# Attention output path: the transpose out of PSUM, the softmax-sum reciprocal and the per-head normalisation redistributed over ACT, DVE and Pool

A Trainium2 kernel in raw Bass, reviewed for correctness before it was run.

## The reference

~~~python
import numpy as np
import jax
import jax.numpy as jnp
def _softmax(x, axis=-1):
    return jax.nn.softmax(x, axis=axis)
def _gelu(x):
    return jax.nn.gelu(x, approximate=True)
def _silu(x):
    return jax.nn.silu(x)
def _sigmoid(x):
    return jax.nn.sigmoid(x)
def _layernorm(x, axis=-1, eps=1e-05):
    m = jnp.mean(x, axis=axis, keepdims=True)
    v = jnp.var(x, axis=axis, keepdims=True)
    return (x - m) / jnp.sqrt(v + eps)
def _scatter_add(tgt, idx, src, axis=0):
    return tgt.at[idx].add(src)
def _segment_sum(src, seg, n):
    return jax.ops.segment_sum(src, seg, n)
kernel_name = 'mk_seq_postln_d1_jaxref_r4_1a34f2'
def setup_inputs(seed: int=0):
    np.random.seed(seed)
    _w = jnp.asarray
    def _L0_attn_setup():
        import jax, jax.numpy as jnp
        import numpy as np
        B, S, D, H = (2, 512, 256, 16)
        DK = D // H
        THETA = 10000.0
        def _rope_tables(seq_len, d_k, theta):
            pos = jnp.arange(seq_len, dtype=jnp.float32)
            dim = jnp.arange(0, d_k, 2, dtype=jnp.float32)
            inv_freq = 1.0 / theta ** (dim / d_k)
            angle = pos[:, None] * inv_freq[None, :]
            angle = jnp.repeat(angle, 2, axis=-1)
            return (jnp.cos(angle), jnp.sin(angle))
        def _apply_rope(x, cos, sin):
            x1 = x[..., ::2]
            x2 = x[..., 1::2]
            x_perm = jnp.stack([-x2, x1], axis=-1).reshape(x.shape)
            return x * cos + x_perm * sin
        key = jax.random.key(seed)
        ks = jax.random.split(key, 5)
        std = np.sqrt(2.0 / (D + D)).astype(np.float32)
        return {'x': jax.random.normal(ks[0], (B, S, D), dtype=jnp.float32), 'Wq': jax.random.normal(ks[1], (D, D), dtype=jnp.float32) * std, 'Wk': jax.random.normal(ks[2], (D, D), dtype=jnp.float32) * std, 'Wv': jax.random.normal(ks[3], (D, D), dtype=jnp.float32) * std, 'Wo': jax.random.normal(ks[4], (D, D), dtype=jnp.float32) * std}
    _L0_attn_in = _L0_attn_setup()
    def _L0_ffn_setup():
        import jax, jax.numpy as jnp
        import numpy as np
        H = 256
        I = 512
        E = 8
        B, S = (2, 1024)
        EPS = 1e-05
        INIT = 0.02
        def _layernorm(x, w, b):
            mu = jnp.mean(x, axis=-1, keepdims=True)
            var = jnp.mean(jnp.square(x - mu), axis=-1, keepdims=True)
            return (x - mu) * jax.lax.rsqrt(var + EPS) * w + b
        key = jax.random.key(seed)
        ks = jax.random.split(key, 9)
        return {'hidden_states': jax.random.normal(ks[0], (B, S, H), jnp.float32), 'ln_w': jnp.ones((H,), jnp.float32), 'ln_b': jnp.zeros((H,), jnp.float32), 'router_w': jax.random.normal(ks[1], (H, E), jnp.float32) * INIT, 'gate_w': jax.random.normal(ks[2], (E, H, I), jnp.float32) * INIT, 'up_w': jax.random.normal(ks[3], (E, H, I), jnp.float32) * INIT, 'down_w': jax.random.normal(ks[4], (E, I, H), jnp.float32) * INIT, 'sh_gate': jax.random.normal(ks[5], (H, I), jnp.float32) * INIT, 'sh_up': jax.random.normal(ks[6], (H, I), jnp.float32) * INIT, 'sh_down': jax.random.normal(ks[7], (I, H), jnp.float32) * INIT}
    _L0_ffn_in = _L0_ffn_setup()
    _d = {'L0_attn_x': _L0_attn_in['x'], 'L0_attn_Wq': _L0_attn_in['Wq'], 'L0_attn_Wk': _L0_attn_in['Wk'], 'L0_attn_Wv': _L0_attn_in['Wv'], 'L0_attn_Wo': _L0_attn_in['Wo'], 'L0_ffn_ln_w': _L0_ffn_in['ln_w'], 'L0_ffn_ln_b': _L0_ffn_in['ln_b'], 'L0_ffn_router_w': _L0_ffn_in['router_w'], 'L0_ffn_gate_w': _L0_ffn_in['gate_w'], 'L0_ffn_up_w': _L0_ffn_in['up_w'], 'L0_ffn_down_w': _L0_ffn_in['down_w'], 'L0_ffn_sh_gate': _L0_ffn_in['sh_gate'], 'L0_ffn_sh_up': _L0_ffn_in['sh_up'], 'L0_ffn_sh_down': _L0_ffn_in['sh_down']}
    _x0 = _d['L0_attn_x']
    _d['L0_attn_x'] = jax.random.normal(jax.random.fold_in(jax.random.key(seed), 1), (4, 1024, 256), dtype=_x0.dtype)
    del _x0
    return _d
def reference(L0_attn_x, L0_attn_Wq, L0_attn_Wk, L0_attn_Wv, L0_attn_Wo, L0_ffn_ln_w, L0_ffn_ln_b, L0_ffn_router_w, L0_ffn_gate_w, L0_ffn_up_w, L0_ffn_down_w, L0_ffn_sh_gate, L0_ffn_sh_up, L0_ffn_sh_down):
    def _L0_attn_ref(x, Wq, Wk, Wv, Wo):
        import jax, jax.numpy as jnp
        import numpy as np
        B, S, D, H = (2, 512, 256, 16)
        DK = D // H
        THETA = 10000.0
        def _rope_tables(seq_len, d_k, theta):
            pos = jnp.arange(seq_len, dtype=jnp.float32)
            dim = jnp.arange(0, d_k, 2, dtype=jnp.float32)
            inv_freq = 1.0 / theta ** (dim / d_k)
            angle = pos[:, None] * inv_freq[None, :]
            angle = jnp.repeat(angle, 2, axis=-1)
            return (jnp.cos(angle), jnp.sin(angle))
        def _apply_rope(x, cos, sin):
            x1 = x[..., ::2]
            x2 = x[..., 1::2]
            x_perm = jnp.stack([-x2, x1], axis=-1).reshape(x.shape)
            return x * cos + x_perm * sin
        seq_len = x.shape[-2]
        def split_heads(t):
            return t.reshape(*t.shape[:-1], H, DK).swapaxes(-3, -2)
        Q = split_heads(jnp.einsum('bsd,od->bso', x, Wq))
        K = split_heads(jnp.einsum('bsd,od->bso', x, Wk))
        V = split_heads(jnp.einsum('bsd,od->bso', x, Wv))
        cos, sin = _rope_tables(seq_len, DK, THETA)
        Q = _apply_rope(Q, cos, sin)
        K = _apply_rope(K, cos, sin)
        scale = 1.0 / np.sqrt(DK).astype(np.float32)
        logits = jnp.einsum('bhnd,bhmd->bhnm', Q, K) * scale
        causal = jnp.tril(jnp.ones((seq_len, seq_len), dtype=bool))
        logits = jnp.where(causal, logits, -jnp.inf)
        probs = jax.nn.softmax(logits, axis=-1)
        attn = jnp.einsum('bhnm,bhmd->bhnd', probs, V)
        attn = attn.swapaxes(-3, -2).reshape(*x.shape[:-1], D)
        return jnp.einsum('bsd,od->bso', attn, Wo)
    def _L0_ffn_ref(hidden_states, ln_w, ln_b, router_w, gate_w, up_w, down_w, sh_gate, sh_up, sh_down):
        import jax, jax.numpy as jnp
        import numpy as np
        H = 256
        I = 512
        E = 8
        B, S = (2, 1024)
        EPS = 1e-05
        INIT = 0.02
        def _layernorm(x, w, b):
            mu = jnp.mean(x, axis=-1, keepdims=True)
            var = jnp.mean(jnp.square(x - mu), axis=-1, keepdims=True)
            return (x - mu) * jax.lax.rsqrt(var + EPS) * w + b
        b, s, h = hidden_states.shape
        normed = _layernorm(hidden_states, ln_w, ln_b)
        xf = normed.reshape(-1, h)
        logits = xf @ router_w
        top_idx = jnp.argmax(logits, axis=-1)
        top_score = jax.nn.sigmoid(jnp.max(logits, axis=-1))
        def body(acc, ew):
            g, u, d, e = ew
            w = jnp.where(top_idx == e, top_score, 0.0)[:, None]
            xe = xf * w
            hmid = jax.nn.silu(xe @ g) * (xe @ u)
            return (acc + hmid @ d, None)
        routed, _ = jax.lax.scan(body, jnp.zeros_like(xf), (gate_w, up_w, down_w, jnp.arange(E)))
        shared = jax.nn.silu(xf @ sh_gate) * (xf @ sh_up) @ sh_down
        moe_out = (routed + shared).reshape(b, s, h)
        return hidden_states + moe_out
    x = L0_attn_x
    x = _layernorm(x + _L0_attn_ref(x, L0_attn_Wq, L0_attn_Wk, L0_attn_Wv, L0_attn_Wo), axis=-1)
    x = _layernorm(x + _L0_ffn_ref(x, L0_ffn_ln_w, L0_ffn_ln_b, L0_ffn_router_w, L0_ffn_gate_w, L0_ffn_up_w, L0_ffn_down_w, L0_ffn_sh_gate, L0_ffn_sh_up, L0_ffn_sh_down), axis=-1)
    return x
_drawn_inputs = setup_inputs
def setup_inputs(seed=0):
    import zlib
    import numpy as np
    out = dict(_drawn_inputs(seed))
    spreads = {'L0_ffn_ln_w': (1.0, 0.6), 'L0_ffn_ln_b': (0.0, 0.8)}
    factors = {'L0_ffn_router_w': 8.0,
     'L0_ffn_gate_w': 8.0,
     'L0_ffn_up_w': 8.0,
     'L0_ffn_down_w': 8.0,
     'L0_ffn_sh_gate': 4.632,
     'L0_ffn_sh_up': 4.541,
     'L0_ffn_sh_down': 4.569}
    for name, (base, spread) in spreads.items():
        noise = np.random.default_rng([zlib.crc32(name.encode()), seed]).standard_normal(out[name].shape)
        drawn = base * np.exp(spread * noise) if base else spread * noise
        out[name] = jnp.asarray(drawn.astype(out[name].dtype))
    for name, factor in factors.items():
        out[name] = (out[name] * factor).astype(out[name].dtype)
    return out
~~~

## The kernel before

This version passed the check below.

Parts that the change does not touch are left out, as marked.

~~~python
from contextlib import ExitStack
import itertools
import concourse.bass as bass
from concourse import mybir
import numpy as np
F32 = mybir.dt.float32
BF16 = mybir.dt.bfloat16
I32 = mybir.dt.int32
ALU = mybir.AluOpType
ACT = mybir.ActivationFunctionType
X = mybir.AxisListType.X
P = 128
BATCH, SEQ, D = 4, 1024, 256
HEADS = 16
DK = D // HEADS
TOKENS = BATCH * SEQ
DC = D // P
BLOCK = 512
BT = BLOCK // P
BLOCKS = TOKENS // BLOCK
TILES = TOKENS // P
SEQ_TILES = SEQ // P
GROUP = 4
GROUPS = HEADS // GROUP
UNITS = BATCH * GROUPS
GD = GROUP * DK
THETA = 10000.0
EPS = 1e-5
NEG = -3.0e38
PARTS = 3
K_PART = [0, 0, 1, 1, 0, 2]
Q_PART = [0, 1, 0, 1, 2, 0]
ROWS = DK * len(K_PART)
ROWS_MAX = ROWS + PARTS
EXPERTS = 8
INNER = 512
IC = INNER // P
REGION = TOKENS + P
HALF = P // 2
SPLITS = 5
FULLS = 31
LISTED = FULLS + SPLITS - 1
SLOTS = FULLS + SPLITS
SPLIT_FROM = 16
RECORD = D + 16
SQUARE = 32
def wait(eng, semaphore, value):
    if not isinstance(value, int) or value > 0:
        eng.wait_ge(semaphore, value)
def stand(eng, marker):
    eng.sem_inc(marker, 1)
class Bufs:
    def __init__(self, nc, ctx):
        self.nc, self.ctx = nc, ctx
    def sb(self, name, shape, dtype=F32):
        return self.ctx.enter_context(self.nc.sbuf_tensor(name, shape, dtype))
    def ps(self, name, shape, dtype=F32):
        return self.ctx.enter_context(self.nc.psum_tensor(name, shape, dtype))
    def sem(self, name):
        return self.ctx.enter_context(self.nc.semaphore(name))
class Unit:
    RING = 3
    def __init__(self, i, slot, turn):
        self.i, self.slot, self.turn = i, slot, turn
    def ahead(self, k):
        return Unit(self.i + k, (self.slot + k) % self.RING, self.turn + (self.slot + k) // self.RING)
    def exists(self):
        return not isinstance(self.i, int) or self.i < UNITS
    @staticmethod
    def number(i):
        return Unit(i, i % Unit.RING, i // Unit.RING)
def each_unit(step):
    for i in range(UNITS):
        step(Unit.number(i))
OWN_STEPS = 8
# ... lines 76 to 111 left out
class Maxima:
    BANKS = 3
# ... lines 114 to 142 left out
    def load(self, sp, u, which):
        for n in which:
# ... lines 145 to 147 left out
            sp.dma_start(stack[e * DK:(e + 1) * DK, u.slot].rearrange("d h t -> d (h t)"),
                         src[u.i, part[e]].rearrange("(d h) t -> d (h t)", h=GROUP)).then_inc(self.loaded[u.slot], 16)
    def send_neg(self, sp, u):
        if not u.exists():
# ... lines 152 to 157 left out
    def bank_free(self, pe, kind, u, n):
# ... lines 159 to 166 left out
        else:
            pe.wait_ge(self.normed, 2 * u + n + 1)
    def find_max(self, pe, u, which):
        if not u.exists():
            return
        nc = self.nc
        for n in which:
            h0, heads, t, chunk, keys = self.pieces[n]
            if n == 0:
                pe.wait_ge(self.loaded[u.slot], 16 * self.STACK_DMAS * (u.turn + 1))
            self.bank_free(pe, "piece", u.i, n)
            for k in range(heads):
# ... lines 179 to 202 left out
    def reduce(self, dve, u, which):
# ... lines 204 to 206 left out
        for n in which:
# ... lines 208 to 211 left out
            if chunk == t // BT and heads == 1:
                wait(dve, self.piece_reduced, self.PIECES * u.i + n - 3)
                stand(dve, self.dve_stood)
                nc.vector.tensor_tensor_reduce(
                    self.masked_out[:, n % 6, :keys], self.bank("piece", u.i, n)[:, :keys],
                    self.mask_wide[:, BLOCK - keys:], 1.0, NEG, ALU.add, ALU.max,
                    self.maxima[:, u.slot, chunk, h0:h0 + 1, t]).then_inc(self.piece_reduced, 1)
                continue
            nc.vector.tensor_reduce(self.maxima[:, u.slot, chunk, h0:h0 + heads, t],
# ... lines 221 to 258 left out
def project(nc, io, keep, scratch):
    v_all, m, qk_ps = keep["v_all"], keep["maxima"], keep["qk_ps"]
    first, second = Unit.number(0), Unit.number(1)
    PAIRS = 2 * BLOCKS
    RING = 4
    LATE = 8
# ... lines 265 to 268 left out
    with ExitStack() as ctx:
# ... lines 270 to 299 left out
        def _(sp):
# ... lines 301 to 325 left out
            for k in range(PAIRS):
                store(k)
                if k == 3:
                    for r in range(RING):
                        sp.wait_ge(stored[r], 16 * GROUPS)
                for n in stacks_after[k]:
                    m.load(sp, second if n >= m.STACK_DMAS else first, [n % m.STACK_DMAS])
# ... lines 333 to 335 left out
            for r in range(RING):
                sp.wait_ge(stored[r], 16 * GROUPS * PAIRS // RING)
        @block.tensor
        def _(pe):
# ... lines 340 to 398 left out
        def _(act):
            def high(k):
                act.wait_ge(rot_ready, k + 1)
                wait(act, stored[k % RING], 16 * GROUPS * (k // RING))
                nc.scalar.copy(parts[:, k % RING, 0], rot[:, k % 2]).then_inc(high_ready, 1)
            def mid(k):
                act.wait_ge(rest_ready, k + 1)
                nc.scalar.copy(parts[:, k % RING, 1], rest[:, k % 2]).then_inc(mid_ready, 1)
            def keep_v(k):
                i, half = k // 2, k % 2
# ... lines 409 to 411 left out
                nc.scalar.copy(dst.rearrange("p g t e -> p t g e"),
                               v_ps[:, k % 2].rearrange("p t (g e) -> p t g e", g=GROUPS)).then_inc(v_kept, 1)
            for k in range(PAIRS):
                high(k)
# ... lines 416 to 427 left out
        def _(dve):
            def turn(k):
# ... lines 430 to 435 left out
                wait(dve, rot_ready, k)
                nc.vector.tensor_tensor(sined_ps[:], qk_ps[:, k % 2], sin, ALU.mult).then_inc(qk_read, 1)
            def add(k):
                dve.wait_ge(qk_read, k + 1)
# ... lines 440 to 481 left out
def rope_tables():
# ... lines 483 to 486 left out
    cos, sin = np.cos(angle)[pair], np.sin(angle)[pair]
    scale = np.float32(DK ** -0.5)
    both = np.stack([cos * scale, sin * scale, cos, sin], axis=1).astype(np.float32)
    return np.ascontiguousarray(both.reshape(P, 4, 2, BLOCK).transpose(0, 2, 1, 3))
def rope_order():
    return [(g * GROUP + h) * DK + 2 * j + e
            for e in range(2) for g in range(GROUPS) for j in range(DK // 2) for h in range(GROUP)]
class Front:
    RANKS = P
    QUAD = 32
    VEC_STEPS = 17
    CONSTS = 15
    def __init__(self, nc, io, keep, scratch, b):
# ... lines 500 to 503 left out
        self.sh_up = b.sb("sh_up_sb", [P, DC, INNER])
        self.router = b.sb("router_sb", [P, DC, self.QUAD])
        self.logits = b.sb("logits", [P, BT, self.QUAD])
        self.ln_w = b.sb("ln_w_sb", [P, D])
        self.ln_b = b.sb("ln_b_sb", [P, D])
        self.res = b.sb("res", [P, 2, BT, D])
        self.heads = b.sb("heads_in", [P, 2, DC, BLOCK])
        self.heads_t = b.sb("heads_t", [P, DC, BLOCK])
        self.heads_out = b.sb("heads_out", [P, 2, BLOCK // SQUARE, DK])
        self.out_sb = b.sb("out_sb", [P, BLOCK])
        self.out_t = b.sb("out_t", [P, BLOCK])
        self.recip = b.sb("recip", [P, 2, BLOCK // SQUARE])
        self.out_copied, self.out_turned, self.recip_done = b.sem("out_copied"), b.sem("out_turned"), b.sem("recip_done")
        self.normed = keep["maxima"].normed
        self.heads_stored = [b.sem("heads_stored0"), b.sem("heads_stored1")]
        self.x1 = b.sb("x1", [P, 2, BT, D])
        self.xf = b.sb("xf", [P, BT, D])
        self.xf_t = b.sb("xf_t", [P, 2, DC, BLOCK])
        self.row = b.sb("row", [P, 2, BT, D])
        self.stats = b.sb("stats", [P, BT, 6])
        self.moments = b.sb("moments", [P, BT, 2])
        self.var_eps = b.sb("var_eps", [P, BT])
        self.rstd = b.sb("rstd", [P, BT])
        self.minus_half = b.sb("minus_half", [P, BT])
        self.top = b.sb("top", [P, BT])
        self.score = b.sb("score", [P, 2, BT])
        self.is_top = b.sb("is_top", [P, BT, EXPERTS])
        self.candidate = b.sb("candidate", [P, BT, EXPERTS])
        self.number = b.sb("number", [P, BT, EXPERTS])
        self.number_i = b.sb("number_i", [P, BT, EXPERTS], I32)
        self.first = b.sb("first", [P, BT])
# ... lines 535 to 557 left out
        self.routed, self.chosen_made, self.ranked, self.placed = (
            b.sem("routed"), b.sem("chosen_made"), b.sem("ranked"), b.sem("placed"))
        self.moments_made, self.rstd_made = b.sem("moments_made"), b.sem("rstd_made")
        self.pool_step = b.sem("pool_step")
        self.top_made, self.tanh_made, self.score_made, self.row_made, self.token_used = (
            b.sem("top_made"), b.sem("tanh_made"), b.sem("score_made"), b.sem("row_made"), b.sem("token_used"))
        self.rows_scattered = [b.sem("rows_scattered0"), b.sem("rows_scattered1")]
        self.sums_scattered = [b.sem("sums_scattered0"), b.sem("sums_scattered1")]
        self.front_step, self.up_done, self.added = b.sem("front_step"), b.sem("up_done"), b.sem("added")
        self.row_tails_set, self.sum_tails_set = b.sem("row_tails_set"), b.sem("sum_tails_set")
        self.dve_stood, self.pool_stood = b.sem("dve_stood"), b.sem("pool_stood")
        self.front_ps = self.route_ps = None
    def turn_out(self, dve, u, c):
        if u.i < 0:
            return
        k = 2 * u.i + c
        dve.wait_ge(self.out_copied, k + 1)
        wait(dve, self.normed, k)
        self.nc.vector.transpose(self.out_t[:], self.out_sb[:]).then_inc(self.out_turned, 1)
    def normalise(self, dve, u, c):
        if u.i < 0:
            return
        nc = self.nc
        k = 2 * u.i + c
        dve.wait_ge(self.out_turned, k + 1)
        wait(dve, self.heads_stored[c], 16 * GROUP * u.i)
        rows = self.out_t[:].rearrange("p (b e) -> p b e", e=SQUARE)
        nc.vector.reciprocal(self.recip[:, c], rows[:, :, DK]).then_inc(self.recip_done, 1)
        dve.wait_ge(self.recip_done, k + 1)
        nc.vector.tensor_tensor(self.heads_out[:, c], rows[:, :, :DK],
                                self.recip[:, c].unsqueeze(2).to_broadcast([P, BLOCK // SQUARE, DK]),
                                ALU.mult).then_inc(self.normed, 1)
    def store_heads(self, sp, u, c):
        if u.i < 0:
            return
        sp.wait_ge(self.normed, 2 * u.i + c + 1)
        rows = self.scratch["heads"][u.i, c].rearrange("(b i) (h d) -> h i b d", i=SQUARE, h=GROUP)
        for h in range(GROUP):
            sp.dma_start(rows[h], self.heads_out[SQUARE * h:SQUARE * (h + 1), c]).then_inc(self.heads_stored[c], 16)
    def load(self, sp, i, batch, odd):
        wait(sp, self.xf_made, i - 1)
        wait(sp, self.heads_turned, i - 1)
        sp.dma_start(self.res[:, odd], self.x_blocks[i]).then_inc(self.res_in[odd], 16)
        for g in range(GROUPS):
            for half in range(GD // SQUARE):
                c, a = divmod(g * GD + half * SQUARE, P)
                sp.dma_start(self.heads[a:a + SQUARE, odd, c].rearrange("i (b j) -> i b j", j=SQUARE),
                             self.scratch["heads"][batch * GROUPS + g, odd].rearrange(
                                 "(b i) (k j) -> k i b j", i=SQUARE, j=SQUARE)[half]).then_inc(self.heads_in[odd], 16)
    def times_wo(self, pe, i, batch, odd, tiles=range(BT)):
# ... lines 608 to 645 left out
    def turn_heads(self, dve, i, batch, odd):
        dve.wait_ge(self.heads_in[odd], 16 * GROUPS * GD // SQUARE * (batch + 1))
        wait(dve, self.wo_done, i)
        self.nc.vector.transpose(self.heads_t[:].rearrange("p c n -> p (c n)"),
                                 self.heads[:, odd].rearrange("p c n -> p (c n)")).then_inc(self.heads_turned, 1)
    def keep_xf(self, act, copy, i, batch, odd):
        act.wait_ge(self.xf_turned, i + 1)
        wait(act, self.up_done, BT * (i - 1))
        copy(self.xf_t[:, odd], self.front_ps[:]).then_inc(self.xf_t_kept, 1)
    def make_tanh(self, act, i, batch, odd):
        nc = self.nc
# ... lines 657 to 731 left out
    def make_score(self, dve, i, batch, odd):
        nc = self.nc
        dve.wait_ge(self.tanh_made, i + 1)
        wait(dve, self.row_made, i)
        nc.vector.tensor_scalar(self.score[:, 1], self.score[:, 0], 0.5, 0.5, ALU.mult, ALU.add).then_inc(self.score_made, 1)
    def find_place(self, dve, i, batch, odd):
        nc = self.nc
# ... lines 739 to 763 left out
    def make_consts(self, pool):
# ... lines 765 to 779 left out
        nc.gpsimd.tensor_copy(self.tail_row[:, D:D + 1], self.tail_token_i[:]).then_inc(self.const_step, 1)
        nc.gpsimd.tensor_copy(self.number[:], self.number_i[:]).then_inc(self.const_step, 1)
        nc.gpsimd.affine_select(out=self.before[:], in_=self.before[:], compare_op=ALU.is_gt, fill=0.0, base=0,
                                pattern=[[1, P]], channel_multiplier=-1).then_inc(self.const_step, 1)
        pool.wait_ge(self.const_step, self.CONSTS)
    def fill_tails(self, sp):
        sp.wait_ge(self.const_step, self.CONSTS)
        for e in range(EXPERTS):
            first = slice(e * REGION, e * REGION + P)
            sp.dma_start(self.scratch["rows"][first], self.tail_row[:, :D]).then_inc(self.row_tails_set, 16)
            sp.dma_start(self.scratch["sums"][first], self.tail_row[:]).then_inc(self.sum_tails_set, 16)
    def start_vector(self, dve):
# ... lines 792 to 799 left out
                                    ALU.add).then_inc(self.vec_const, 1)
        dve.wait_ge(self.vec_const, 4)
    def load_small(self, sp):
        io = self.io
        sp.wait_ge(self.const_step, self.CONSTS)
        sp.dma_start(self.router[:, :, :EXPERTS], io["router_w"].rearrange("(c p) n -> p c n", p=P)).then_inc(self.small_in, 16)
        sp.dma_start(self.ln_w[:], io["ln_w"].partition_broadcast(P)).then_inc(self.small_in, 16)
        sp.dma_start(self.ln_b[:], io["ln_b"].partition_broadcast(P)).then_inc(self.small_in, 16)
    def load_shared(self, sp, tile, name):
        sp.dma_start(tile[:], self.io[name].rearrange("(c p) n -> p c n", p=P)).then_inc(self.ffn_in, 16)
def attend(nc, io, keep, scratch):
    ident, v_all, m, f = keep["ident"], keep["v_all"], keep["maxima"], keep["front"]
    heads_stored, out_copied, out_turned = f.heads_stored, f.out_copied, f.out_turned
    OPEN = {"turn_heads": (UNITS - 2, 8), "times_wo": (UNITS - 2, 9), "norm": (UNITS - 1, 0), "scale": (UNITS - 1, 3),
            "turn_xf": (UNITS - 1, 7), "route": (UNITS - 1, 9)}
    RING = Unit.RING
    steps, places = m.steps, m.places
    STEPS = len(steps)
    DIAGONAL = [s for s, (c, mt, _) in enumerate(steps) if mt >= BT * c]
    k_stack, q_stack, normed = m.k_stack, m.q_stack, m.normed
    with ExitStack() as ctx:
        b = Bufs(nc, ctx)
        probs = b.sb("probs", [P, RING, GROUP, BLOCK])
        v_ones = b.sb("v_ones", [P, RING, SEQ_TILES, GROUP, 2 * DK])
        scores_ps = b.ps("scores_ps", [P, 2, 2, BLOCK])
        out_ps = b.ps("out_ps", [P, BLOCK])
        v_filled, v_grouped = b.sem("v_filled"), b.sem("v_grouped")
        scores_done, exp_done, masked = b.sem("scores_done"), b.sem("exp_done"), b.sem("masked")
        pv_done = b.sem("pv_done")
        pool_stood = m.pool_stood
        f.front_ps, f.route_ps = m.max_ps[:, :DC], m.max_ps[:, 0]
        block = ctx.enter_context(nc.Block(no_gpsimd_drain=True))
        @block.sync
        def _(sp):
            def load(u):
                if not u.exists():
                    return
                wait(sp, scores_done, 2 * STEPS * (u.i - 2))
                m.load(sp, u, range(m.STACK_DMAS))
            def step(u):
                load(u.ahead(2))
                if u.i == GROUPS:
                    f.load_small(sp)
                if u.i == GROUPS + 1:
                    f.load_shared(sp, f.sh_gate, "sh_gate")
                if u.i == GROUPS + 2:
                    f.load_shared(sp, f.sh_up, "sh_up")
                if u.i in (GROUPS + 4, GROUPS + 6):
                    for c in range(2):
                        sp.wait_ge(heads_stored[c], 16 * GROUP * GROUPS)
                    odd = (u.i - GROUPS - 4) // 2
                    f.load(sp, odd, 0, odd)
                f.store_heads(sp, u.ahead(-1), 1)
                f.store_heads(sp, u, 0)
                m.send_neg(sp, u.ahead(1))
                if u.i == GROUPS + 8:
                    f.fill_tails(sp)
            each_unit(step)
        @block.tensor
        def _(pe):
            def score(u, s, pair):
                c, mt, n0 = steps[s]
                if s == 0 and pair == 0:
                    pe.wait_ge(m.neg_loaded, 16 * PARTS * (u.i + 1))
                wait(pe, exp_done, 2 * (STEPS * u.i + s) + pair - 1)
                for k in range(2):
                    h = 2 * pair + k
                    last = nc.tensor.matmul(scores_ps[:, pair, k, n0:],
                                            k_stack[:ROWS_MAX, u.slot, h, mt * P:(mt + 1) * P],
                                            q_stack[:ROWS_MAX, u.slot, h, c * BLOCK + n0:(c + 1) * BLOCK],
                                            start=True, stop=True)
                last.then_inc(scores_done, 1)
            def times_v(u, s):
                if isinstance(u.i, int) and u.i < 0:
                    return
                c, mt, n0 = steps[s]
                if s == 0:
                    pe.wait_ge(v_grouped, u.i + 1)
                if mt == 0:
                    wait(pe, out_copied, 2 * u.i + c)
                if s in DIAGONAL:
                    pe.wait_ge(masked, len(DIAGONAL) * u.i + DIAGONAL.index(s) + 1)
                else:
                    pe.wait_ge(exp_done, 2 * (STEPS * u.i + s) + 2)
                last_of_chunk = s + 1 == STEPS or steps[s + 1][0] != c
                for h in range(GROUP):
                    last = nc.tensor.matmul(out_ps[32 * h:32 * h + 32, n0:], v_ones[:, u.slot, mt, h],
                                            probs[:, s % RING, h, n0:], start=(mt == 0), stop=last_of_chunk)
                last.then_inc(pv_done, 1)
            def step(u):
                for s in range(STEPS):
                    behind = u if s else u.ahead(-1)
                    ahead = u.ahead(1) if s < OWN_STEPS else u.ahead(2)
                    if (u.i, s) == OPEN["times_wo"]:
                        pe.wait_ge(m.piece_reduced, m.PIECES * UNITS)
                    if (u.i, s) == OPEN["turn_xf"]:
                        f.turn_xf(pe, 0, 0, 0)
                    if (u.i, s) == OPEN["route"]:
                        f.route(pe, 0, 0, 0)
                    score(u, s, 0)
                    m.find_max(pe, ahead, places[3 * s])
                    if s == 9:
                        m.turn_max(pe, u.ahead(1))
                    score(u, s, 1)
                    m.find_max(pe, ahead, places[3 * s + 1])
                    if (u.i, s) == OPEN["times_wo"]:
                        f.times_wo(pe, 0, 0, 0, range(BT // 2))
                    if (u.i, s) == (OPEN["times_wo"][0], OPEN["times_wo"][1] + 1):
                        f.times_wo(pe, 0, 0, 0, range(BT // 2, BT))
                    times_v(behind, (s - 1) % STEPS)
                    m.find_max(pe, ahead, places[3 * s + 2])
            pe.wait_ge(m.k_ones, 1)
            each_unit(step)
            f.count_ranks(pe, 0, 0, 0)
            times_v(Unit.number(UNITS - 1), STEPS - 1)
        @block.scalar
        def _(act):
            def exp(u, s):
                c, mt, n0 = steps[s]
                wait(act, pv_done, STEPS * u.i + s - 2)
                for pair in range(2):
                    act.wait_ge(scores_done, 2 * (STEPS * u.i + s) + pair + 1)
                    nc.scalar.activation(probs[:, s % RING, 2 * pair:2 * pair + 2, n0:],
                                         scores_ps[:, pair, :, n0:], ACT.Exp).then_inc(exp_done, 1)
            def copy_out(u, c):
                if isinstance(u.i, int) and u.i < 0:
                    return
                act.wait_ge(pv_done, STEPS * u.i + (BT if c == 0 else STEPS))
                wait(act, out_turned, 2 * u.i + c)
                nc.scalar.copy(f.out_sb[:], out_ps[:]).then_inc(out_copied, 1)
            def step(u):
                for s in range(STEPS):
                    if s == 1:
                        copy_out(u.ahead(-1), 1)
                    if s == 5:
                        copy_out(u, 0)
                    if s == 9:
                        m.negate(act, u.ahead(1))
                    exp(u, s)
            each_unit(step)
            copy_out(Unit.number(UNITS - 1), 1)
        @block.vector
        def _(dve):
            def step(u):
                for s in range(STEPS):
                    if s == 2:
                        f.turn_out(dve, u.ahead(-1), 1)
                    if s == 4:
                        f.normalise(dve, u.ahead(-1), 1)
                    if s == 6:
                        f.turn_out(dve, u, 0)
                    if s == 7:
                        f.normalise(dve, u, 0)
                    if s == OWN_STEPS:
                        m.combine(dve, u.ahead(1))
                    if (u.i, s) == OPEN["turn_heads"]:
                        f.start_vector(dve)
                        f.turn_heads(dve, 0, 0, 0)
                    if (u.i, s) == (OPEN["times_wo"][0], OPEN["times_wo"][1] + 1):
                        f.add_heads(dve, 0, 0, 0)
                    if (u.i, s) == OPEN["norm"]:
                        f.norm_first(dve, 0, 0, 0)
                    if (u.i, s) == OPEN["scale"]:
                        f.scale_second(dve, 0, 0, 0)
                        f.shift_second(dve, 0, 0, 0)
                    if (u.i, s) == OPEN["turn_xf"]:
                        f.keep_xf(dve, nc.vector.tensor_copy, 0, 0, 0)
                    if (u.i, s) == OPEN["route"]:
                        f.choose(dve, 0, 0, 0)
                    for slot in range(3 * s, 3 * s + 3):
                        m.reduce(dve, u.ahead(1) if s < OWN_STEPS else u.ahead(2), places[slot])
            m.reduce(dve, Unit.number(1), range(m.EARLY - 2, m.EARLY))
            each_unit(step)
            f.find_place(dve, 0, 0, 0)
        @block.gpsimd
        def _(pool):
            for r in range(RING):
                nc.gpsimd.memset(v_ones[:, r], 1.0).then_inc(v_filled, 1)
            def group_v(u):
                if not u.exists():
                    return
                wait(pool, pv_done, STEPS * (u.i - 2))
                pool.wait_ge(v_filled, min(u.i + 1, RING))
                stand(pool, pool_stood)
                nc.gpsimd.tensor_copy(v_ones[:, u.slot, :, :, :DK],
                                      v_all[:, u.i].rearrange("p t (h d) -> p t h d", h=GROUP)).then_inc(v_grouped, 1)
            def drop_later_keys(u, s):
                c, mt, n0 = steps[s]
                pool.wait_ge(exp_done, 2 * (STEPS * u.i + s) + 2)
                stand(pool, pool_stood)
                tile = probs[:, s % RING, :, n0:n0 + P]
                nc.gpsimd.affine_select(out=tile, in_=tile, compare_op=ALU.is_ge, fill=0.0, base=0,
                                        pattern=[[0, GROUP], [1, P]], channel_multiplier=-1).then_inc(masked, 1)
            def step(u):
                for s in range(STEPS):
                    if s in DIAGONAL:
                        drop_later_keys(u, s)
                    if s == 8:
                        group_v(u.ahead(1))
                    if s == 9:
                        m.split_neg(pool, u.ahead(1))
                        if u.i == 0:
                            pool.wait_ge(m.neg_split, 4 * 2)
                            f.make_consts(pool)
                    if (u.i, s) == OPEN["norm"]:
                        f.make_rstd(pool, 0, 0)
                    if (u.i, s) == OPEN["scale"]:
                        f.make_rstd(pool, 0, 1)
            group_v(Unit.number(0))
            each_unit(step)
def by_batch(eng, step):
# ... lines 1011 to 1014 left out
def feed(nc, io, keep, scratch, out):
    ident, wo_t, gate_w, up_w, down_w = keep["ident"], keep["wo_t"], keep["gate"], keep["up"], keep["down"]
    f = keep["front"]
    ROW_RING, SUM_RING = 4, 3
# ... lines 1019 to 1027 left out
    with ExitStack() as ctx:
# ... lines 1029 to 1115 left out
        def _(sp):
            sp.dma_start(sh_down[:], io["sh_down"].rearrange("(c p) n -> p c n", p=P)).then_inc(down_in, 16)
            sp.wait_ge(f.heads_stored[0], 16 * GROUP * (UNITS - 1))
            sp.wait_ge(f.heads_stored[1], 16 * GROUP * (UNITS - 1))
            def step(batch):
                if not (isinstance(batch, int) and batch == 0):
# ... lines 1122 to 1124 left out
                if isinstance(batch, int) and batch == 0:
                    f.store_heads(sp, Unit.number(UNITS - 1), 1)
                    sp.wait_ge(f.heads_stored[0], 16 * GROUP * UNITS)
                    sp.wait_ge(f.heads_stored[1], 16 * GROUP * UNITS)
            by_batch(sp, step)
            def load_rows(j):
# ... lines 1131 to 1328 left out
        def _(act):
# ... lines 1330 to 1333 left out
            def copy_gate(j):
# ... lines 1335 to 1337 left out
                if is_split(j):
                    act.wait_ge(halves_made, 1)
                    for h in range(2):
                        k = 2 * (j - SPLIT_FROM) + h
                        e = act.value_load(half_owner_i[0:1, k:k + 1], min_val=0, max_val=EXPERTS - 1)
                        stand(act, act_stood)
                        nc.scalar.copy(gate_now[:, h], gate_w[:, e]).then_inc(gate_copied, 1)
                    return
                w = full_of(j)
                e = act.value_load(owner_i[0:1, w:w + 1], min_val=0, max_val=EXPERTS - 1)
                stand(act, act_stood)
                nc.scalar.copy(gate_now[:, w % 2], gate_w[:, e]).then_inc(gate_copied, 1)
            def keep_split(j):
                if not is_split(j):
                    return
                act.wait_ge(split_turned, j - SPLIT_FROM + 1)
                nc.scalar.copy(silu[:, j % 2], front_ps[:, 0]).then_inc(split_kept, 1)
            def copy_down(j):
                if not is_split(j):
# ... lines 1357 to 1362 left out
                stand(act, act_stood)
                nc.scalar.copy(down_now[:, 0], down_w[:, e]).then_inc(down_copied[0], 1)
            def load_weights(e):
                for name in ("gate", "up"):
# ... lines 1367 to 1406 left out
        def _(dve):
            def times_up(i, t):
# ... lines 1409 to 1413 left out
                else:
                    wait(dve, down_done, BT * i)
                    out = shared_t[:, t]
                nc.vector.tensor_tensor(out, silu[:, t % 2], up_ps[:, t % 2], ALU.mult).then_inc(hidden_made, 1)
            def add_shared(i, t, odd, batch):
                dve.wait_ge(down_done, BT * i + t + 1)
# ... lines 1420 to 1423 left out
                nc.vector.scalar_tensor_tensor(total[:, odd, t, :D], x1[:, odd, t], 2.0, block_down(i, t),
                                               ALU.mult, ALU.add).then_inc(added, 1)
            def turn_rows(j):
                if j >= SLOTS:
                    return
                dve.wait_ge(rows_in[j % ROW_RING], 16 * rows_loads(j))
                if j >= 2:
                    dve.wait_ge(up_done, TILES + j - 1)
                nc.vector.transpose(rows_t[:, j % 2], rows[:, j % ROW_RING]).then_inc(rows_turned, 1)
            def copy_up(j):
                if j >= SLOTS:
# ... lines 1435 to 1567 left out
            def step(batch):
                last = isinstance(batch, int) and batch == BATCH - 1
                block_step(2 * batch, 0, batch, batch, None if last else batch + 1)
                if last:
# ... lines 1572 to 1574 left out
                    copy_up(0)
                block_step(2 * batch + 1, 1, batch, *[None if last else batch + 1] * 2)
            def add_sum(j):
                dve.wait_ge(down_done, TILES + j + 1)
# ... lines 1579 to 1588 left out
                nc.vector.bn_stats(slot_stats[:], final[:, j % 2]).then_inc(slot_stats_made, 1)
                dve.wait_ge(slot_stats_made, j + 1)
                stand(dve, dve_stood)
                nc.vector.bn_aggr(slot_moments[:, j % 2], slot_stats[:]).then_inc(slot_moments_made, 1)
            def normalise(j):
                dve.wait_ge(slot_rstd_made, j + 1)
                dve.wait_ge(slot_moments_made, j + 1)
                nc.vector.tensor_scalar(final[:, j % 2], final[:, j % 2], slot_moments[:, j % 2, 0:1],
                                        slot_rstd[:, j % 2:j % 2 + 1], ALU.subtract, ALU.mult).then_inc(final_made, 1)
            dve.wait_ge(total_zeroed, 1)
            f.make_score(dve, 0, 0, 0)
            f.turn_heads(dve, 1, 0, 1)
            f.turn_out(dve, Unit.number(UNITS - 1), 1)
            f.normalise(dve, Unit.number(UNITS - 1), 1)
            by_batch(dve, step)
            for j in range(SLOTS):
                turn_rows(j + 2)
                if j + 1 < SLOTS:
                    times_up(BLOCKS, j + 1)
                if j >= 1:
                    normalise(j - 1)
                copy_up(j + 2)
                copy_down(j + 1)
                add_sum(j)
                make_halves(j - 2)
            normalise(SLOTS - 1)
        @block.gpsimd
        def _(pool):
            def scatter_rows(i, odd):
                pool.wait_ge(placed, i + 1)
                pool.wait_ge(row_made, i + 1)
                stand(pool, pool_stood)
                for t in range(BT):
                    nc.gpsimd.indirect_dma_start(
                        scratch["rows"], bass.IndirectOffsetOnAxis(place_i[:, odd, t:t + 1], 0),
                        row[:, odd, t], None).then_inc(rows_scattered[odd], 16)
            def scatter_sums(i, odd, tiles=range(BT)):
                pool.wait_ge(token_used, i + 1)
                for t in tiles:
                    pool.wait_ge(added, BT * i + t + 1)
                    stand(pool, pool_stood)
                    nc.gpsimd.indirect_dma_start(
                        scratch["sums"], bass.IndirectOffsetOnAxis(place_i[:, odd, t:t + 1], 0),
                        total[:, odd, t], None).then_inc(sums_scattered[odd], 16)
            def front(i, odd):
                f.make_rstd(pool, i, 0)
                f.make_rstd(pool, i, 1)
                if not isinstance(i, int) or i >= 2:
                    scatter_sums(i - 2, odd)
                if isinstance(i, int) and i == BLOCKS - 1:
                    scatter_sums(i - 1, 1 - odd, range(BT - 1))
                scatter_rows(i, odd)
            def step(batch):
                front(2 * batch + 1, 1)
                if not (isinstance(batch, int) and batch == BATCH - 1):
                    front(2 * batch + 2, 0)
            def make_slot_rstd(j):
# ... lines 1646 to 1650 left out
                pool.wait_ge(slot_var_made, j + 1)
                nc.gpsimd.tensor_tensor(slot_rstd[:, j % 2:j % 2 + 1], slot_var[:], minus_half[:, 0:1],
                                        ALU.pow).then_inc(slot_rstd_made, 1)
            def scatter_out(j):
                pool.wait_ge(final_made, j + 1)
                pool.wait_ge(targets_made, j + 1)
                if j >= 1:
                    pool.wait_ge(out_stored[(j - 1) % 2], 16 * ((j - 1) // 2 + 1))
                nc.gpsimd.indirect_dma_start(
                    out, bass.IndirectOffsetOnAxis(target_i[:, j % 2:j % 2 + 1], 0),
                    final[:, j % 2], None).then_inc(out_stored[j % 2], 16)
            nc.gpsimd.memset(total[:, :, :, D:], 0.0).then_inc(total_zeroed, 1)
            pool.wait_ge(row_tails_set, 16 * EXPERTS)
            pool.wait_ge(sum_tails_set, 16 * EXPERTS)
            scatter_rows(0, 0)
            by_batch(pool, step)
            scatter_sums(BLOCKS - 2, 0, range(BT - 1, BT))
            scatter_sums(BLOCKS - 1, 1)
            for j in range(SLOTS):
                if j >= 1:
                    scatter_out(j - 1)
                make_slot_rstd(j)
            scatter_out(SLOTS - 1)
            pool.wait_ge(out_stored[0], 16 * ((SLOTS + 1) // 2))
            pool.wait_ge(out_stored[1], 16 * (SLOTS // 2))
def layer(nc, io, out):
    scratch = {
        "qk": [nc.dram_tensor(f"{n}_parts", [UNITS, PARTS, GD, SEQ], BF16).ap() for n in "qk"],
        "heads": nc.dram_tensor("heads_rows", [UNITS, 2, BLOCK, GD], F32).ap(),
        "rows": nc.dram_tensor("expert_rows", [EXPERTS * REGION, D], F32).ap(),
        "sums": nc.dram_tensor("expert_sums", [EXPERTS * REGION, RECORD], F32).ap(),
# ... lines 1682 to 1705 left out
_INPUTS = {
# ... lines 1707 to 1711 left out
def kernel(**inputs):
# ... lines 1713 to 1725 left out
    io = {name: nc.dram_tensor(f"in_{name}", a.shape, mybir.dt.from_np(a.dtype), kind="ExternalInput").ap()
          for name, a in arrays.items()}
    out = nc.dram_tensor("out", [TOKENS + P, D], F32, kind="ExternalOutput").ap()
# ... lines 1729 to 1732 left out
~~~

## The change

The scalar engine no longer copies the finished attention output from PSUM to SBUF. DVE transposes straight out of `out_ps` into one of two SBUF buffers, chosen by chunk, and then takes the reciprocal of the softmax sums. The broadcast multiply moves to Pool, so ACT is left to its exponentials and DVE to its maxima. The last chunk's transpose now ends the attention block, and its reciprocal and multiply open the feed block.

~~~diff
--- before.py
+++ after.py
@@ -512,9 +512,9 @@
         self.heads_out = b.sb("heads_out", [P, 2, BLOCK // SQUARE, DK])
         self.out_sb = b.sb("out_sb", [P, BLOCK])
         self.out_t = b.sb("out_t", [P, BLOCK])
         self.recip = b.sb("recip", [P, 2, BLOCK // SQUARE])
-        self.out_copied, self.out_turned, self.recip_done = b.sem("out_copied"), b.sem("out_turned"), b.sem("recip_done")
+        self.out_turned, self.recip_done, self.pool_stood_n = b.sem("out_turned"), b.sem("recip_done"), b.sem("pool_stood_n")
         self.normed = keep["maxima"].normed
         self.heads_stored = [b.sem("heads_stored0"), b.sem("heads_stored1")]
         self.x1 = b.sb("x1", [P, 2, BT, D])
         self.xf = b.sb("xf", [P, BT, D])
@@ -566,28 +566,33 @@
         self.front_step, self.up_done, self.added = b.sem("front_step"), b.sem("up_done"), b.sem("added")
         self.row_tails_set, self.sum_tails_set = b.sem("row_tails_set"), b.sem("sum_tails_set")
         self.dve_stood, self.pool_stood = b.sem("dve_stood"), b.sem("pool_stood")
         self.front_ps = self.route_ps = None
-    def turn_out(self, dve, u, c):
+    def turned(self, c):
+        return (self.out_t if c else self.out_sb)[:]
+    def turn_out(self, dve, out_ps, pv_done, u, c):
         if u.i < 0:
             return
         k = 2 * u.i + c
-        dve.wait_ge(self.out_copied, k + 1)
-        wait(dve, self.normed, k)
-        self.nc.vector.transpose(self.out_t[:], self.out_sb[:]).then_inc(self.out_turned, 1)
-    def normalise(self, dve, u, c):
+        dve.wait_ge(pv_done, (BT + SEQ_TILES) * u.i + (BT + SEQ_TILES if c else BT))
+        wait(dve, self.normed, k - 1)
+        self.nc.vector.transpose(self.turned(c), out_ps[:]).then_inc(self.out_turned, 1)
+    def invert_sums(self, dve, u, c):
         if u.i < 0:
             return
-        nc = self.nc
-        k = 2 * u.i + c
-        dve.wait_ge(self.out_turned, k + 1)
-        wait(dve, self.heads_stored[c], 16 * GROUP * u.i)
-        rows = self.out_t[:].rearrange("p (b e) -> p b e", e=SQUARE)
-        nc.vector.reciprocal(self.recip[:, c], rows[:, :, DK]).then_inc(self.recip_done, 1)
-        dve.wait_ge(self.recip_done, k + 1)
-        nc.vector.tensor_tensor(self.heads_out[:, c], rows[:, :, :DK],
-                                self.recip[:, c].unsqueeze(2).to_broadcast([P, BLOCK // SQUARE, DK]),
-                                ALU.mult).then_inc(self.normed, 1)
+        dve.wait_ge(self.out_turned, 2 * u.i + c + 1)
+        rows = self.turned(c).rearrange("p (b e) -> p b e", e=SQUARE)
+        self.nc.vector.reciprocal(self.recip[:, c], rows[:, :, DK]).then_inc(self.recip_done, 1)
+    def normalise(self, pool, u, c):
+        if u.i < 0:
+            return
+        pool.wait_ge(self.recip_done, 2 * u.i + c + 1)
+        wait(pool, self.heads_stored[c], 16 * GROUP * u.i)
+        stand(pool, self.pool_stood_n)
+        rows = self.turned(c).rearrange("p (b e) -> p b e", e=SQUARE)
+        self.nc.gpsimd.tensor_tensor(self.heads_out[:, c], rows[:, :, :DK],
+                                     self.recip[:, c].unsqueeze(2).to_broadcast([P, BLOCK // SQUARE, DK]),
+                                     ALU.mult).then_inc(self.normed, 1)
     def store_heads(self, sp, u, c):
         if u.i < 0:
             return
         sp.wait_ge(self.normed, 2 * u.i + c + 1)
@@ -808,9 +813,9 @@
     def load_shared(self, sp, tile, name):
         sp.dma_start(tile[:], self.io[name].rearrange("(c p) n -> p c n", p=P)).then_inc(self.ffn_in, 16)
 def attend(nc, io, keep, scratch):
     ident, v_all, m, f = keep["ident"], keep["v_all"], keep["maxima"], keep["front"]
-    heads_stored, out_copied, out_turned = f.heads_stored, f.out_copied, f.out_turned
+    out_turned = f.out_turned
     OPEN = {"turn_heads": (UNITS - 2, 8), "times_wo": (UNITS - 2, 9), "norm": (UNITS - 1, 0), "scale": (UNITS - 1, 3),
             "turn_xf": (UNITS - 1, 7), "route": (UNITS - 1, 9)}
     RING = Unit.RING
     steps, places = m.steps, m.places
@@ -845,9 +850,9 @@
                 if u.i == GROUPS + 2:
                     f.load_shared(sp, f.sh_up, "sh_up")
                 if u.i in (GROUPS + 4, GROUPS + 6):
                     for c in range(2):
-                        sp.wait_ge(heads_stored[c], 16 * GROUP * GROUPS)
+                        sp.wait_ge(f.heads_stored[c], 16 * GROUP * GROUPS)
                     odd = (u.i - GROUPS - 4) // 2
                     f.load(sp, odd, 0, odd)
                 f.store_heads(sp, u.ahead(-1), 1)
                 f.store_heads(sp, u, 0)
@@ -875,9 +880,9 @@
                 c, mt, n0 = steps[s]
                 if s == 0:
                     pe.wait_ge(v_grouped, u.i + 1)
                 if mt == 0:
-                    wait(pe, out_copied, 2 * u.i + c)
+                    wait(pe, out_turned, 2 * u.i + c)
                 if s in DIAGONAL:
                     pe.wait_ge(masked, len(DIAGONAL) * u.i + DIAGONAL.index(s) + 1)
                 else:
                     pe.wait_ge(exp_done, 2 * (STEPS * u.i + s) + 2)
@@ -920,37 +925,18 @@
                 for pair in range(2):
                     act.wait_ge(scores_done, 2 * (STEPS * u.i + s) + pair + 1)
                     nc.scalar.activation(probs[:, s % RING, 2 * pair:2 * pair + 2, n0:],
                                          scores_ps[:, pair, :, n0:], ACT.Exp).then_inc(exp_done, 1)
-            def copy_out(u, c):
-                if isinstance(u.i, int) and u.i < 0:
-                    return
-                act.wait_ge(pv_done, STEPS * u.i + (BT if c == 0 else STEPS))
-                wait(act, out_turned, 2 * u.i + c)
-                nc.scalar.copy(f.out_sb[:], out_ps[:]).then_inc(out_copied, 1)
             def step(u):
                 for s in range(STEPS):
-                    if s == 1:
-                        copy_out(u.ahead(-1), 1)
-                    if s == 5:
-                        copy_out(u, 0)
                     if s == 9:
                         m.negate(act, u.ahead(1))
                     exp(u, s)
             each_unit(step)
-            copy_out(Unit.number(UNITS - 1), 1)
         @block.vector
         def _(dve):
             def step(u):
                 for s in range(STEPS):
-                    if s == 2:
-                        f.turn_out(dve, u.ahead(-1), 1)
-                    if s == 4:
-                        f.normalise(dve, u.ahead(-1), 1)
-                    if s == 6:
-                        f.turn_out(dve, u, 0)
-                    if s == 7:
-                        f.normalise(dve, u, 0)
                     if s == OWN_STEPS:
                         m.combine(dve, u.ahead(1))
                     if (u.i, s) == OPEN["turn_heads"]:
                         f.start_vector(dve)
@@ -966,12 +952,21 @@
                         f.keep_xf(dve, nc.vector.tensor_copy, 0, 0, 0)
                     if (u.i, s) == OPEN["route"]:
                         f.choose(dve, 0, 0, 0)
                     for slot in range(3 * s, 3 * s + 3):
+                        if slot == 2:
+                            f.turn_out(dve, out_ps, pv_done, u.ahead(-1), 1)
+                        if slot == 5:
+                            f.invert_sums(dve, u.ahead(-1), 1)
+                        if slot == 14:
+                            f.turn_out(dve, out_ps, pv_done, u, 0)
+                        if slot == 16:
+                            f.invert_sums(dve, u, 0)
                         m.reduce(dve, u.ahead(1) if s < OWN_STEPS else u.ahead(2), places[slot])
             m.reduce(dve, Unit.number(1), range(m.EARLY - 2, m.EARLY))
             each_unit(step)
             f.find_place(dve, 0, 0, 0)
+            f.turn_out(dve, out_ps, pv_done, Unit.number(UNITS - 1), 1)
         @block.gpsimd
         def _(pool):
             for r in range(RING):
                 nc.gpsimd.memset(v_ones[:, r], 1.0).then_inc(v_filled, 1)
@@ -993,8 +988,12 @@
             def step(u):
                 for s in range(STEPS):
                     if s in DIAGONAL:
                         drop_later_keys(u, s)
+                    if s == 2:
+                        f.normalise(pool, u.ahead(-1), 1)
+                    if s == 8:
+                        f.normalise(pool, u, 0)
                     if s == 8:
                         group_v(u.ahead(1))
                     if s == 9:
                         m.split_neg(pool, u.ahead(1))
@@ -1597,10 +1596,9 @@
                                         slot_rstd[:, j % 2:j % 2 + 1], ALU.subtract, ALU.mult).then_inc(final_made, 1)
             dve.wait_ge(total_zeroed, 1)
             f.make_score(dve, 0, 0, 0)
             f.turn_heads(dve, 1, 0, 1)
-            f.turn_out(dve, Unit.number(UNITS - 1), 1)
-            f.normalise(dve, Unit.number(UNITS - 1), 1)
+            f.invert_sums(dve, Unit.number(UNITS - 1), 1)
             by_batch(dve, step)
             for j in range(SLOTS):
                 turn_rows(j + 2)
                 if j + 1 < SLOTS:
@@ -1659,8 +1657,9 @@
                 nc.gpsimd.indirect_dma_start(
                     out, bass.IndirectOffsetOnAxis(target_i[:, j % 2:j % 2 + 1], 0),
                     final[:, j % 2], None).then_inc(out_stored[j % 2], 16)
             nc.gpsimd.memset(total[:, :, :, D:], 0.0).then_inc(total_zeroed, 1)
+            f.normalise(pool, Unit.number(UNITS - 1), 1)
             pool.wait_ge(row_tails_set, 16 * EXPERTS)
             pool.wait_ge(sum_tails_set, 16 * EXPERTS)
             scatter_rows(0, 0)
             by_batch(pool, step)
~~~

## The check

The check is the build for the chip, then a run in the instruction-level simulator with its race detector on. The run must end, and the outputs must be finite and agree with the reference within bounds. The ways it can end:

A. it passes
B. a data race: two accesses to the same memory (SBUF, PSUM or DRAM) that nothing orders, a PSUM bank conflict among them
C. a semaphore race: a wait that different increments can meet, or an increment or clear that is not ordered with a wait and can change what the wait sees
D. deadlock or hang: instructions wait on each other for ever, whether the build finds the cycle, the simulator stops, or the run times out
E. NaN or inf turns up in an output or on the way
F. wrong values: finite, but they differ from the reference by more than the check allows
G. a read of memory that was never written or still holds another tile's data, or an access out of bounds
H. the build refuses the kernel: no space, an operand or instruction that the hardware rules do not allow, or a check of the builder such as low-precision accumulation
I. the chip stops the program with an error

## The review, before the run

**`out_ps`, one bank.**
- PE writes it and DVE's transpose reads it. STEPS is 12 (4 + 8).
- The transpose waits `pv_done` >= 12u+4 for chunk 0 and 12u+12 for chunk 1. These are the counts after `times_v(u,3)` and `times_v(u,11)`.
- PE reopens the bank only after `wait(pe, out_turned, 2 * u.i + c)`, so every earlier transpose has finished. ACT no longer touches the bank.
- All four quadrants and 512 columns are written: mt = 0 has n0 = 0 and covers the full width.
- A VectorE read of fp32 PSUM is allowed, and this transpose has only one tensor input.

**`out_sb` / `out_t`.**
- Chunk 0 uses one buffer and chunk 1 the other, so transpose k overwrites the data of k-2.
- `wait(self.normed, k - 1)` means multiplies 0..k-2 are done. Pool's read of k-2 is therefore finished. DVE's own reciprocal of k-2 is also finished, because Pool waited on `recip_done` first.

**`recip[:, c]`.**
- DVE writes it after its own `out_turned` wait, and Pool reads it after `recip_done` >= 2u+c+1.
- The next write to the same half follows a transpose that already waited for Pool's earlier multiply.
- `recip_done` also covers the transposed rows for Pool, since DVE waited on `out_turned` before issuing the reciprocal.

**`heads_out[:, c]`.**
- Pool waits `heads_stored[c]` >= 64u, which is four DMAs of 16 for each earlier unit. SP waits `normed`.
- No two units' stores of one chunk are in flight together, so the count cannot be met by a mixture.

**Order inside a unit.**
- At PE s=0, `times_v(u-1,11)` precedes `places[2]`. DVE's `turn_out` at slot 2 precedes reducing that place.
- At s=4, `times_v(u,3)` precedes `places[14]`, which matches slot 14. PE next needs `out_turned` at s=1 and s=5, after those slots.
- Pool's multiply at s=2 needs the reciprocal from slot 5 (s=1). That needs only PE work through s=1, and `drop_later_keys(u,0)` is already behind it.
- Pool's multiply at s=8 needs slot 16 (s=5).
- SP sends negatives for u+1 after `normed` 2u+1. Pool raises that at s=8, before `split_neg` at s=9.
- In unit 15, `norm_first` needs `make_rstd` from Pool s=0, ahead of the s=2 multiply. The s=3 `make_rstd` follows a reciprocal from DVE s=1. No cycle appears.

**Tail.**
- PE runs `count_ranks`, then the last `times_v`. DVE runs `find_place`, then the last `turn_out`, which needs `pv_done` 192 and `normed` 30. Pool reaches 31 in attend.
- In feed, DVE runs `invert_sums` after `total_zeroed`, `make_score` and `turn_heads`. Of these only `total_zeroed` is Pool's, and it is raised before Pool's `normalise`.
- SP's wait for `normed` 32 is met. The block boundary that already protected ACT's final PSUM read now protects DVE's.

**Builder rules and numerics.**
- `pool_stood_n` takes the place of `out_copied`, so the semaphore count is unchanged. It is only incremented in the shown code.
- Pool's operands are all in SBUF, with [128,16,16] shapes and a broadcast second input. The arithmetic is the same fp32 reciprocal and multiply.

**Least trusted place.** `bank_free` in `Maxima` ends with `pe.wait_ge(self.normed, 2 * u + n + 1)`, and most of its body is not shown. If a max bank is still charged to an "out" user, PE could ask for `normed` 2u+1 around s=7. Pool now raises that only after `drop_later_keys(u, 8)`, which needs PE's scores of s=8, and the result would be a hang. In the shown code nothing on PE writes the attention output into those banks, and `normed` is unpacked in `attend` without being used. The branch therefore looks like a remnant of an older layout, but the missing lines do not prove it. A second, smaller doubt is whether the builder accepts a PSUM source for `nc.vector.transpose`.

Chances: A 75%, B 4%, C 3%, D 10%, E 1%, F 2%, G 1%, H 3%, I 1%.

Forecast: A.

## The result

The version passed the check. It also gave the right result on a Trainium2 chip.

## Why

The run passed the simulator's check and gave the right result on a chip. No run with one wait removed is shown, so every slip named below was not run.

**`out_ps`.** PE writes this bank and DVE's transpose now reads it directly. The transpose waits on `dve.wait_ge(pv_done, (BT + SEQ_TILES) * u.i + (BT + SEQ_TILES if c else BT))`. That is 12u+4 for chunk 0 and 12u+12 for chunk 1, the same totals that ACT's removed `copy_out` used if STEPS is 12. PE overwrites the bank only after `wait(pe, out_turned, 2 * u.i + c)`, so all 2u+c earlier transposes have ended. With one count less, that wait would no longer keep a matmul from writing the bank while DVE reads it. The Trainium skill's page "PSUM — Partial Sum Buffer" says such accesses are not arbitrated and count as a collision.

**`out_sb` and `out_t`.** `turned(c)` gives each chunk its own buffer, so transpose k overwrites the data of transpose k-2. `wait(self.normed, k - 1)` means that multiplies 0 to k-2 are finished. Each multiply waited on `recip_done`, so DVE's reciprocal over the same data is finished too. The old wait of k suited a single buffer. A wait of k-2 would no longer cover Pool's read of k-2 by itself, and its order would rest on longer chains through the other engines.

**`recip` and `heads_out`.** Pool reads `recip[:, c]` after `pool.wait_ge(self.recip_done, 2 * u.i + c + 1)`. DVE rewrites that half only after a transpose that has already waited for the older multiply. Pool rewrites `heads_out[:, c]` after `heads_stored[c]` reaches 64u, which is four DMAs of 16 for each earlier unit. SP starts those DMAs only after `normed`.

**The order of three engines.** The multiply gives Pool a new wait in the middle of its masking work.
- In Pool's code, `normalise(u-1, 1)` stands at s=2, before `drop_later_keys(u, 3)` at s=3.
- In PE's code, `times_v(u, 3)` stands in step s=4 and needs that mask.
- In DVE's code, `invert_sums(u-1, 1)` stands at slot 5, before `turn_out(u, 0)` at slot 14, which needs `times_v(u, 3)`.

Pool's wait is therefore met by DVE work at slot 5, which needs PE only through s=1. Had `invert_sums(u-1, 1)` been placed after the slot-14 transpose, there would be a cycle. Pool would wait for the reciprocal, PE for the mask, and DVE for PE.

For chunk 0, `times_v(u, 3)` comes before `places[14]` in PE's order, so slot 14 can be met. PE first needs that transpose at `times_v(u, 4)` in step s=5, after `places[16]`. The reciprocal at slot 16 comes before Pool's multiply at s=8.

**The last chunk.** `out_ps` belongs to the `ExitStack` of `attend`, so the final `turn_out` now ends DVE's attend program. It waits for `pv_done` 192 and `normed` 30. Pool reaches 30 at s=2 of unit 15. The buffers `out_t`, `recip` and `heads_out` belong to `Front` and are still used in `feed`. There `invert_sums` raises the 32nd `recip_done`, Pool raises the 32nd `normed`, and SP's `store_heads` waits for exactly that. Pool raises `total_zeroed` before its `normalise`, so DVE is not held by it.

**Not settled.** The pass does not tell whether the `normed` branch of `bank_free` is ever taken, or is taken and met in time. `pool_stood_n` is only incremented in the shown code, and its purpose is not shown.

## On a chip

The version also gave the right result on a Trainium2 chip. That result does not show whether other timings could bring out an overlap that this run did not. The Trainium skill's page "PSUM — Partial Sum Buffer" reports that colliding reads near the edge of the overlap can return wrong data even without the error. The code's `pv_done` and `out_turned` waits are what rule out such an overlap on `out_ps`.

## The review in hindsight

The forecast was right. Two steps decided it. One was working out `wait(self.normed, k - 1)` against two alternating buffers: "Pool's read of k-2 is therefore finished." The other was placing Pool's new waits among the other engines' steps: "Pool's multiply at s=2 needs the reciprocal from slot 5 (s=1). That needs only PE work through s=1". Together they cover the reuse of the two buffers and one cycle that the move to Pool could have opened.

The review named `bank_free` as the least trusted place. It reasoned from the visible PE code that the branch looked unused, and admitted that this was not proof. The pass shows no hang there, but not which explanation is true. The doubt about a PSUM source for `nc.vector.transpose` is settled, because the build accepted it. No real flaw was found in the steps it worked out.

## What to carry to other kernels

When a copy out of PSUM is dropped and a later stage reads the bank directly, check that the wait that reopens the bank names the new reader's semaphore with a count that covers every earlier read. When one buffer becomes two, recount each reuse wait: here transpose k needed multiply k-2 finished, and `normed` at k-1 says so. When work moves to another engine, place its new waits in code order among what that engine already owes the others, and follow the chain back until it ends. Also check that a last access to a scoped buffer stays inside its scope.
